# First raw Bass version of the layer: LayerNorm, the fp16-split polynomial and SiLU branches, and the ternary/int8 BitNet branch, on five engine programs with hand-placed semaphores

A Trainium2 kernel in raw Bass, reviewed for correctness before it was run.

## The reference

~~~python
import numpy as np
import jax
import jax.numpy as jnp
def _softmax(x, axis=-1):
    return jax.nn.softmax(x, axis=axis)
def _gelu(x):
    return jax.nn.gelu(x, approximate=True)
def _silu(x):
    return jax.nn.silu(x)
def _sigmoid(x):
    return jax.nn.sigmoid(x)
def _layernorm(x, axis=-1, eps=1e-05):
    m = jnp.mean(x, axis=axis, keepdims=True)
    v = jnp.var(x, axis=axis, keepdims=True)
    return (x - m) / jnp.sqrt(v + eps)
def _scatter_add(tgt, idx, src, axis=0):
    return tgt.at[idx].add(src)
def _segment_sum(src, seg, n):
    return jax.ops.segment_sum(src, seg, n)
kernel_name = 'mk_prb_d1_jaxref_r8_49486a'
def setup_inputs(seed: int=0):
    np.random.seed(seed)
    _w = jnp.asarray
    def _L0_attn_setup():
        import jax, jax.numpy as jnp
        import numpy as np
        B, T, H, S, F, G = (2, 256, 512, 128, 1248, 6)
        GRAD_ORDER_MIN = 4
        THD = 2.5
        key = jax.random.key(seed)
        ks = jax.random.split(key, 9)
        sc = 0.02
        hidden_states = jax.random.normal(ks[0], (B, T, H), jnp.float32)
        up_w = jax.random.normal(ks[1], (S, H), jnp.float32) * sc
        gate_w = jax.random.normal(ks[2], (S, H), jnp.float32) / np.sqrt(H)
        local_point = jax.random.normal(ks[3], (S,), jnp.float32)
        local_approx_output = jax.random.normal(ks[4], (H, S), jnp.float32) * sc
        fuse_weight = jax.random.normal(ks[5], (H, S, G), jnp.float32) * sc
        discount_factor = jnp.asarray(np.cumsum(np.log(np.arange(1, G + 1, dtype=np.float64))), jnp.float32)
        ffn_gate_w = jax.random.normal(ks[6], (F, H), jnp.float32) * sc
        ffn_up_w = jax.random.normal(ks[7], (F, H), jnp.float32) * sc
        ffn_down_w = jax.random.normal(ks[8], (H, F), jnp.float32) * sc
        return {'hidden_states': hidden_states, 'up_w': up_w, 'gate_w': gate_w, 'local_point': local_point, 'local_approx_output': local_approx_output, 'fuse_weight': fuse_weight, 'discount_factor': discount_factor, 'ffn_gate_w': ffn_gate_w, 'ffn_up_w': ffn_up_w, 'ffn_down_w': ffn_down_w}
    _L0_attn_in = _L0_attn_setup()
    def _L0_ffn_setup():
        import jax, jax.numpy as jnp
        import numpy as np
        import math
        SQRT7 = math.sqrt(7.0)
        EPS = 1e-05
        def int4_quant(x):
            beta = jnp.mean(jnp.abs(x), axis=-1, keepdims=True)
            x_q = jnp.clip(jnp.round(x * SQRT7 / (beta + EPS)), -8, 7)
            return x_q * (beta * SQRT7) / SQRT7
        def int8_quant(x):
            gamma = jnp.max(jnp.abs(x), axis=-1, keepdims=True)
            x_q = jnp.clip(jnp.round(x * 127.0 / (gamma + EPS)), -128, 127)
            return x_q * gamma / 127.0
        def bitlinear(x, w, scale):
            w_mean = jnp.mean(jnp.abs(w))
            w_q = jnp.clip(jnp.round(w / (w_mean + EPS)), -1.0, 1.0)
            w_eff = w_q * w_mean * scale
            return jnp.einsum('...i,oi->...o', x, w_eff)
        key = jax.random.key(seed)
        ks = jax.random.split(key, 4)
        H, I = (512, 1376)
        B, S = (2, 256)
        x = jax.random.normal(ks[0], (B, S, H), dtype=jnp.float32)
        w_gate = jax.random.uniform(ks[1], (I, H), jnp.float32, -1.0, 1.0) / np.sqrt(H)
        w_up = jax.random.uniform(ks[2], (I, H), jnp.float32, -1.0, 1.0) / np.sqrt(H)
        w_down = jax.random.uniform(ks[3], (H, I), jnp.float32, -1.0, 1.0) / np.sqrt(I)
        ones = jnp.ones((1,), jnp.float32)
        return {'x': x, 'w_gate': w_gate, 'w_up': w_up, 'w_down': w_down, 's_gate': ones, 's_up': ones, 's_down': ones}
    _L0_ffn_in = _L0_ffn_setup()
    _d = {'L0_attn_hidden_states': _L0_attn_in['hidden_states'], 'L0_attn_up_w': _L0_attn_in['up_w'], 'L0_attn_gate_w': _L0_attn_in['gate_w'], 'L0_attn_local_point': _L0_attn_in['local_point'], 'L0_attn_local_approx_output': _L0_attn_in['local_approx_output'], 'L0_attn_fuse_weight': _L0_attn_in['fuse_weight'], 'L0_attn_discount_factor': _L0_attn_in['discount_factor'], 'L0_attn_ffn_gate_w': _L0_attn_in['ffn_gate_w'], 'L0_attn_ffn_up_w': _L0_attn_in['ffn_up_w'], 'L0_attn_ffn_down_w': _L0_attn_in['ffn_down_w'], 'L0_ffn_w_gate': _L0_ffn_in['w_gate'], 'L0_ffn_w_up': _L0_ffn_in['w_up'], 'L0_ffn_w_down': _L0_ffn_in['w_down'], 'L0_ffn_s_gate': _L0_ffn_in['s_gate'], 'L0_ffn_s_up': _L0_ffn_in['s_up'], 'L0_ffn_s_down': _L0_ffn_in['s_down']}
    _x0 = _d['L0_attn_hidden_states']
    _d['L0_attn_hidden_states'] = jax.random.normal(jax.random.fold_in(jax.random.key(seed), 1), (2, 1024, 512), dtype=_x0.dtype)
    del _x0
    return _d
def reference(L0_attn_hidden_states, L0_attn_up_w, L0_attn_gate_w, L0_attn_local_point, L0_attn_local_approx_output, L0_attn_fuse_weight, L0_attn_discount_factor, L0_attn_ffn_gate_w, L0_attn_ffn_up_w, L0_attn_ffn_down_w, L0_ffn_w_gate, L0_ffn_w_up, L0_ffn_w_down, L0_ffn_s_gate, L0_ffn_s_up, L0_ffn_s_down):
    def _L0_attn_ref(hidden_states, up_w, gate_w, local_point, local_approx_output, fuse_weight, discount_factor, ffn_gate_w, ffn_up_w, ffn_down_w):
        import jax, jax.numpy as jnp
        import numpy as np
        B, T, H, S, F, G = (2, 256, 512, 128, 1248, 6)
        GRAD_ORDER_MIN = 4
        THD = 2.5
        approx_up = hidden_states @ up_w.T
        gate_pre = hidden_states @ gate_w.T
        delta = gate_pre - local_point
        neg_factor = jnp.where(delta > 0, 1.0, -1.0).astype(hidden_states.dtype)
        delta_abs = jnp.abs(delta)
        log_delta = jnp.log(delta_abs)
        keep = (delta_abs <= THD).astype(hidden_states.dtype)
        approx_out = approx_up @ local_approx_output.T
        for idx in range(G):
            m = idx + 1
            dterm = jnp.exp(log_delta * m - discount_factor[idx])
            if m % 2 == 1:
                dterm = dterm * neg_factor
            tmp = dterm * approx_up
            if m > GRAD_ORDER_MIN:
                tmp = tmp * keep
            approx_out = approx_out + tmp @ fuse_weight[:, :, idx].T
        ffn_out = jax.nn.silu(hidden_states @ ffn_gate_w.T) * (hidden_states @ ffn_up_w.T) @ ffn_down_w.T
        return approx_out + ffn_out
    def _L0_ffn_ref(x, w_gate, w_up, w_down, s_gate, s_up, s_down):
        import jax, jax.numpy as jnp
        import numpy as np
        import math
        SQRT7 = math.sqrt(7.0)
        EPS = 1e-05
        def int4_quant(x):
            beta = jnp.mean(jnp.abs(x), axis=-1, keepdims=True)
            x_q = jnp.clip(jnp.round(x * SQRT7 / (beta + EPS)), -8, 7)
            return x_q * (beta * SQRT7) / SQRT7
        def int8_quant(x):
            gamma = jnp.max(jnp.abs(x), axis=-1, keepdims=True)
            x_q = jnp.clip(jnp.round(x * 127.0 / (gamma + EPS)), -128, 127)
            return x_q * gamma / 127.0
        def bitlinear(x, w, scale):
            w_mean = jnp.mean(jnp.abs(w))
            w_q = jnp.clip(jnp.round(w / (w_mean + EPS)), -1.0, 1.0)
            w_eff = w_q * w_mean * scale
            return jnp.einsum('...i,oi->...o', x, w_eff)
        xq = int4_quant(x)
        gate = bitlinear(xq, w_gate, s_gate)
        up = bitlinear(xq, w_up, s_up)
        gate = jnp.square(jax.nn.relu(gate))
        inter = int8_quant(up * gate)
        return bitlinear(inter, w_down, s_down)
    x = L0_attn_hidden_states
    xn = _layernorm(x, axis=-1)
    x = x + _L0_attn_ref(xn, L0_attn_up_w, L0_attn_gate_w, L0_attn_local_point, L0_attn_local_approx_output, L0_attn_fuse_weight, L0_attn_discount_factor, L0_attn_ffn_gate_w, L0_attn_ffn_up_w, L0_attn_ffn_down_w) + _L0_ffn_ref(xn, L0_ffn_w_gate, L0_ffn_w_up, L0_ffn_w_down, L0_ffn_s_gate, L0_ffn_s_up, L0_ffn_s_down)
    return x
_drawn_inputs = setup_inputs
def setup_inputs(seed=0):
    import zlib
    import numpy as np
    out = dict(_drawn_inputs(seed))
    spreads = {}
    factors = {'L0_attn_local_approx_output': 2.74,
     'L0_attn_ffn_gate_w': 4.188,
     'L0_attn_ffn_up_w': 4.097,
     'L0_attn_ffn_down_w': 4.097}
    for name, (base, spread) in spreads.items():
        noise = np.random.default_rng([zlib.crc32(name.encode()), seed]).standard_normal(out[name].shape)
        drawn = base * np.exp(spread * noise) if base else spread * noise
        out[name] = jnp.asarray(drawn.astype(out[name].dtype))
    for name, factor in factors.items():
        out[name] = (out[name] * factor).astype(out[name].dtype)
    return out
~~~

## The kernel

A first version; none has passed the check yet.

The kernel processes 2048 tokens in four blocks of 512 and overlaps the next block's LayerNorm, int4 quantisation and transposes with the current block's down projections. The float branches use fp16 hi/lo pairs with weights scaled by 64, so three matmuls replace one fp32 product. The ternary branch runs exact small integers in bf16. Raw weights are staged in the slots of split weights, or in memory the main loop later uses for activations, so that everything stays resident in SBUF.

~~~python
import concourse.bass as bass
from concourse import mybir
from concourse.alu_op_type import AluOpType as ALU
from contextlib import ExitStack
ACT = mybir.ActivationFunctionType
F32 = mybir.dt.float32
F16 = mybir.dt.float16
BF16 = mybir.dt.bfloat16
AX_X = mybir.AxisListType.X
RADD = bass.bass_isa.ReduceOp.add
P = 128
MAGIC = 12582912.0
LN_EPS = 1e-5
Q_EPS = 1e-5
SQRT7 = 7.0 ** 0.5
THD = 2.5
WS = 64.0
RING = 3
def spans(n, step):
    return [(o, min(step, n - o)) for o in range(0, n, step)]
def bass_kernel(nc, x, w_s, w_f, w_f_tail, w_poly, w_down, w_bg, w_bu, w_bd, local_point, scal, ident, out):
    TOK, H = x.shape
    S = local_point.shape[0]
    G = w_poly.shape[1] // H - 1
    F = w_down.shape[0]
    I = w_bg.shape[1]
    BLK = 512
    NB = TOK // BLK
    TT = BLK // P
    KC = H // P
    F_TILES = spans(F, P)
    NF = len(F_TILES)
    I_CHUNKS = spans(I, P)
    NI = len(I_CHUNKS)
    B_COLS = spans(I, 512)
    NC = len(B_COLS)
    NM = G + 1
    D_UNITS = NM + NF
    assert S == P and BLK <= 512 and H == 512 and G == 6
    PER_BLOCK = 1 + NF + TT * NC + TT
    assert PER_BLOCK % RING == 0
    FIRST_D = PER_BLOCK - TT
    STEADY = [("S", 0)]
    for n in range(max(NF, TT * NC)):
        STEADY += [("F", n)] * (n < NF) + [("B", n)] * (n < TT * NC)
    FIRST = [("S", 0)] + [("F", n) for n in range(NF)] + [("B", n) for n in range(TT * NC)]
    FRONT = 9
    XN, XQ = 4, 9
    BIT = 9
    BIT_SCALE = 7
    ctx = ExitStack()
    with ctx:
        def sb(name, shape, dt):
            return ctx.enter_context(nc.sbuf_tensor(name, shape, dt))
        def sem(name):
            return ctx.enter_context(nc.semaphore(name))
        NS = 2
        WF = sb("w_sf_split", [P, NS + 2 * NF + 1, 1024], F16)
        WD = sb("w_d_split", [P, D_UNITS + 1, 1024], F16)
        WB = sb("w_bit", [P, 2, KC * I], BF16)
        WBD = sb("w_bit_down", [P, NI, H], BF16)
        REGION = sb("region", [P, I + TT * I // 2 + NI * P // 2 + 2 * H], F32)
        o = 0
        prod = REGION[:, o:o + I]
        o += I
        q8 = REGION[:, o:o + TT * I // 2].bitcast(BF16).rearrange("p (t i) -> p t i", t=TT)
        o += TT * I // 2
        q8T = REGION[:, o:o + NI * P // 2].bitcast(BF16).rearrange("p (c t) -> p c t", c=NI)
        o += NI * P // 2
        res = REGION[:, o:o + 2 * H].rearrange("p (s h) -> p s h", s=2)
        assert max(NI * H, KC * I) <= o + 2 * H
        raw_bd = REGION[:, 0:NI * H]
        raw_bu = REGION[:, 0:KC * I]
        raw_bg = WD[:, :, :].rearrange("p u c -> p (u c)")[:, 0:2 * KC * I].bitcast(F32)
        xT_hi = sb("xT_hi", [P, KC, BLK], F16)
        xT_lo = sb("xT_lo", [P, KC, BLK], F16)
        xqT = sb("xqT", [P, KC, BLK], BF16)
        xin = sb("xin", [P, 2, H], F32)
        xq = sb("xq", [P, 2, H], BF16)
        h_hi = sb("h_hi", [P, NF, BLK], F16)
        h_lo = sb("h_lo", [P, NF, BLK], F16)
        t_hi = sb("t_hi", [P, NM, BLK], F16)
        t_lo = sb("t_lo", [P, NM, BLK], F16)
        half = sb("act_half", [P, RING, 512], F32)
        h32 = sb("h32", [P, 2, BLK], F32)
        t32 = sb("t32", [P, 2, BLK], F32)
        delta = sb("delta", [P, BLK], F32)
        idf = sb("ident_f32", [P, P], F32)
        idb = sb("ident_bf16", [P, P], BF16)
        sc = sb("scalars", [P, 3 + G], F32)
        lp = sb("local_point", [P, 1], F32)
        st6 = sb("st6", [P, 6], F32)
        mv = sb("mean_var", [P, TT, 2], F32)
        ve = sb("var_eps", [P, TT], F32)
        rs = sb("rstd", [P, TT], F32)
        neghalf = sb("neg_half", [P, 1], F32)
        xabs = sb("x_abs_sum", [P, TT], F32)
        beta = sb("beta", [P, TT], F32)
        beta_e = sb("beta_eps", [P, TT], F32)
        rbeta = sb("r_beta", [P, TT], F32)
        b2 = sb("beta_sq", [P, 1], F32)
        cB = sb("prod_scale", [P, 1], F32)
        cBa = sb("prod_scale_abs", [P, 1], F32)
        pmax = sb("prod_max", [P, 1], F32)
        gam = sb("gamma", [P, 1], F32)
        game = sb("gamma_eps", [P, 1], F32)
        rgam = sb("r_gamma", [P, 1], F32)
        qs = sb("q_scale", [P, 1], F32)
        od = sb("out_scale", [P, TT], F32)
        expo = sb("expo", [P, G], F32)
        ratio = sb("ratio", [P, G], F32)
        wabs = sb("w_abs_sum", [P, 3], F32)
        wtail = sb("w_abs_tail", [P, 1], F32)
        wtot = sb("w_abs_total", [P, 3], F32)
        wmean = sb("w_mean", [P, 3], F32)
        wmean_e = sb("w_mean_eps", [P, 3], F32)
        rw = sb("r_w_mean", [P, 3], F32)
        wsc = sb("w_scale", [P, 3], F32)
        bankA = [ctx.enter_context(nc.psum_tensor(f"pair_a{n}", [P, 512], F32)) for n in range(RING)]
        bankB = [ctx.enter_context(nc.psum_tensor(f"pair_b{n}", [P, 512], F32)) for n in range(RING)]
        tpX = ctx.enter_context(nc.psum_tensor("tp_x", [P, 512], F32))
        tpQ = ctx.enter_context(nc.psum_tensor("tp_q", [P, 1024], BF16))
        NQ1 = 8
        tpX_b = tpX[:, :].bitcast(BF16)
        got_x = [sem(f"got_x{s}") for s in range(2)]
        got_res = [sem(f"got_res{s}") for s in range(2)]
        stored = [sem(f"stored{s}") for s in range(2)]
        got_small = sem("got_small")
        got_ws = sem("got_ws")
        got_wf = [sem(f"got_wf{j}") for j in range(NF)]
        got_bit = [sem(f"got_bit{n}") for n in range(3)]
        got_poly = sem("got_poly")
        got_wd = sem("got_wd")
        const_ready = sem("const_ready")
        expo_ready = sem("expo_ready")
        ratio_ready = sem("ratio_ready")
        front_v = sem("front_v")
        rstd_ready = sem("rstd_ready")
        xabs_ready = sem("xabs_ready")
        x_tp = sem("x_transposed")
        xhi_ready = sem("xhi_ready")
        xlo_ready = sem("xlo_ready")
        xqT_ready = sem("xqT_ready")
        w_hi = sem("w_hi")
        w_lo = sem("w_lo")
        bit_abs = sem("bit_abs")
        down_sum = sem("down_sum")
        bit_tot = sem("bit_tot")
        bit_mean = sem("bit_mean")
        bit_round = sem("bit_round")
        bit_clip = sem("bit_clip")
        pair_ready = sem("pair_ready")
        pair_free = sem("pair_free")
        relu_ready = sem("relu_ready")
        half_ready = sem("half_ready")
        term_ready = sem("term_ready")
        keep_v = sem("keep_v")
        t_hi_ready = sem("t_hi_ready")
        t_lo_ready = sem("t_lo_ready")
        h_hi_ready = sem("h_hi_ready")
        h_lo_ready = sem("h_lo_ready")
        bit_v = sem("bit_v")
        q8_round = sem("q8_round")
        q8_tp = sem("q8_transposed")
        q8T_ready = sem("q8T_ready")
        out_v = sem("out_v")
        def w_unit(t, u, part, lo=0, n=512):
            return t[:, u, 512 * part + lo:512 * part + lo + n]
        def raw_unit(t, u, n=512):
            return t[:, u + 1, :].bitcast(F32)[:, 0:n]
        S_UNITS = [(WF, u, 512, P) for u in range(NS)]
        F_UNITS = [(WF, NS + u, KC * F_TILES[u // 2][1], P) for u in range(2 * NF)]
        D_UNIT_K = [P] * NM + [n for _, n in F_TILES]
        D_UNITS_L = [(WD, u, H, D_UNIT_K[u]) for u in range(D_UNITS)]
        UNITS = S_UNITS + F_UNITS + D_UNITS_L
        U_F, U_D = len(S_UNITS), len(S_UNITS) + len(F_UNITS)
        PREP = {
            4: [("sum", 0)], 5: [("mean", 0), ("round", 0)], 6: [("clip", 0), ("sum", 1)],
            7: [("mean", 1), ("round", 1)], 8: [("clip", 1)], 9: [("sum", 2)], 10: [("mean", 2), ("round", 2)],
            11: [("clip", 2)],
        }
        for j in range(2, NF):
            PREP[j - 1] = [("split", U_F + 2 * j), ("split", U_F + 2 * j + 1)] + PREP.get(j - 1, [])
        for u in range(D_UNITS):
            PREP.setdefault(FIRST_D - 1 - (D_UNITS - 1 - u) // 2, []).append(("split", U_D + u))
        def no_prep(i):
            pass
        def unit_wait(eng, n):
            if n < U_F:
                eng.wait_ge(got_ws, 16)
            elif n < U_D:
                eng.wait_ge(got_wf[(n - U_F) // 2], 16)
            elif n < U_D + NM:
                eng.wait_ge(got_poly, 16)
            else:
                eng.wait_ge(got_wd, 32)
        BITS = [
            (raw_bd, WBD[:, :, :].rearrange("p c h -> p (c h)"), NI * H, I * H),
            (raw_bg, WB[:, 0, :], KC * I, I * H),
            (raw_bu, WB[:, 1, :], KC * I, I * H),
        ]
        BD_MAIN = (NI - 1) * H
        BD_TAIL = I_CHUNKS[-1][1]
        BIT_SCAL = [2, 0, 1]
        def parts(m):
            if m == 0:
                return [(slice(0, P), slice(0, BD_MAIN)), (slice(0, BD_TAIL), slice(BD_MAIN, NI * H))]
            return [(slice(0, P), slice(0, KC * I))]
        block = ctx.enter_context(nc.Block())
        @block.sync
        def _(sp):
            x_t = x.rearrange("(n p) h -> n p h", p=P)
            out_t = out.rearrange("(n p) h -> n p h", p=P)
            def load_x(n, s):
                sp.dma_start(xin[:, s, :], x_t[n, :, :]).then_inc(got_x[s], 16)
            def load_res(n, s):
                sp.dma_start(res[:, s, :], x_t[n, :, :]).then_inc(got_res[s], 16)
            load_x(0, 0)
            load_x(1, 1)
            sp.dma_start(idf[:, :], ident).then_inc(got_small, 16)
            sp.dma_start(sc[:, :], scal.partition_broadcast(P)).then_inc(got_small, 16)
            sp.dma_start(lp[:, :], local_point).then_inc(got_small, 16)
            sp.dma_start(WF[:, 1:NS + 1, :].rearrange("p u c -> p (u c)").bitcast(F32), w_s).then_inc(got_ws, 16)
            for j in range(2):
                sp.dma_start(WF[:, NS + 2 * j + 1:NS + 2 * j + 3, :].rearrange("p u c -> p (u c)").bitcast(F32),
                             w_f[:, 1024 * j:1024 * (j + 1)]).then_inc(got_wf[j], 16)
            for n in range(2, TT):
                sp.wait_ge(x_tp, n - 1)
                load_x(n, n % 2)
            for j in range(2, NF - 1):
                sp.dma_start(WF[:, NS + 2 * j + 1:NS + 2 * j + 3, :].rearrange("p u c -> p (u c)").bitcast(F32),
                             w_f[:, 1024 * j:1024 * (j + 1)]).then_inc(got_wf[j], 16)
            tail = KC * F_TILES[-1][1]
            sp.dma_start(WF[:, NS + 2 * NF - 1:NS + 2 * NF + 1, :].bitcast(F32)[:, :, 0:tail],
                         w_f_tail.rearrange("p (u c) -> p u c", u=2)).then_inc(got_wf[NF - 1], 16)
            sp.dma_start(raw_bd[:, 0:BD_MAIN].rearrange("p (c h) -> p c h", h=H),
                         w_bd[0:(NI - 1) * P, :].rearrange("(c p) h -> p c h", p=P)).then_inc(got_bit[0], 16)
            sp.dma_start(raw_bd[0:BD_TAIL, BD_MAIN:NI * H], w_bd[(NI - 1) * P:I, :]).then_inc(got_bit[0], 16)
            sp.dma_start(raw_bg.rearrange("p (k i) -> p k i", k=KC),
                         w_bg.rearrange("(k p) i -> p k i", p=P)).then_inc(got_bit[1], 16)
            sp.wait_ge(bit_clip, 2)
            sp.dma_start(raw_bu.rearrange("p (k i) -> p k i", k=KC),
                         w_bu.rearrange("(k p) i -> p k i", p=P)).then_inc(got_bit[2], 16)
            sp.wait_ge(bit_clip, 4)
            sp.dma_start(WD[:, 1:NM + 1, :].rearrange("p u c -> p (u c)").bitcast(F32), w_poly).then_inc(got_poly, 16)
            sp.dma_start(WD[:, NM + 1:D_UNITS, :].bitcast(F32),
                         w_down[0:(NF - 1) * P, :].rearrange("(c p) h -> p c h", p=P)).then_inc(got_wd, 16)
            sp.dma_start(WD[0:D_UNIT_K[-1], D_UNITS, :].bitcast(F32), w_down[(NF - 1) * P:F, :]).then_inc(got_wd, 16)
            sp.wait_ge(bit_clip, 6)
            load_res(0, 0)
            load_res(1, 1)
            def down(b, front):
                for t in range(TT):
                    n = b * TT + t
                    if front:
                        sp.wait_ge(x_tp, n + 3)
                        load_x(n + TT, t % 2)
                    sp.wait_ge(pair_free, PER_BLOCK * b + FIRST_D + t + 1)
                    sp.dma_start(out_t[n, :, :], res[:, t % 2, :]).then_inc(stored[t % 2], 16)
                    if front or t < TT - 2:
                        sp.wait_ge(stored[t % 2], 16 * (TT // 2) * b + 16 * (t // 2 + 1))
                        load_res(n + 2, t % 2)
            with sp.Fori(0, NB - 1) as b:
                down(b, True)
            down(NB - 1, False)
            for s in range(2):
                sp.wait_ge(stored[s], TOK // P // 2 * 16)
        @block.gpsimd
        def _(pool):
            pool.wait_ge(const_ready, 1)
            def rstd(n, t):
                pool.wait_ge(front_v, FRONT * n + 3)
                nc.gpsimd.tensor_tensor(rs[:, t:t + 1], ve[:, t:t + 1], neghalf[:, :], ALU.pow).then_inc(rstd_ready, 1)
            for t in range(TT):
                rstd(t, t)
            for m in range(3):
                if m == 0:
                    pool.wait_ge(down_sum, 1)
                else:
                    pool.wait_ge(bit_abs, m + 1)
                nc.gpsimd.partition_all_reduce(wtot[:, m:m + 1], wabs[:, m:m + 1], P, RADD).then_inc(bit_tot, 1)
            with pool.Fori(0, NB - 1) as b:
                for t in range(TT):
                    rstd((b + 1) * TT + t, t)
        @block.scalar
        def _(act):
            def front_abs(n, t):
                act.wait_ge(front_v, FRONT * n + XN)
                if not (isinstance(n, int) and n < 2):
                    act.wait_ge(x_tp, n - 1)
                nc.scalar.activation(xq[:, t % 2, :], xin[:, t % 2, :], ACT.Abs,
                                     accum_out=xabs[:, t:t + 1]).then_inc(xabs_ready, 1)
            def front_evac(n, t):
                act.wait_ge(x_tp, n + 1)
                nc.scalar.copy(xT_hi[:, :, P * t:P * (t + 1)],
                               tpX[:, :].rearrange("p (k t) -> p k t", k=KC)).then_inc(xhi_ready, 1)
                nc.scalar.copy(xqT[:, :, P * t:P * (t + 1)],
                               tpQ[:, 0:KC * P].rearrange("p (k t) -> p k t", k=KC)).then_inc(xqT_ready, 1)
            def split_hi(n):
                tensor, u, cols, rows = UNITS[n]
                unit_wait(act, n)
                if n not in (0, U_D):
                    act.wait_ge(w_lo, n)
                nc.scalar.mul(w_unit(tensor, u, 0, 0, cols)[0:rows, :], raw_unit(tensor, u, cols)[0:rows, :],
                              WS).then_inc(w_hi, 1)
            def bit_sum(m):
                raw, dst, _, _ = BITS[m]
                act.wait_ge(got_bit[m], 32 if m == 0 else 16)
                for k, (rows, cols) in enumerate(parts(m)):
                    to = wabs[:, m:m + 1] if k == 0 else wtail[rows, :]
                    last = nc.scalar.activation(dst[rows, cols], raw[rows, cols], ACT.Abs, accum_out=to)
                last.then_inc(bit_abs, 1)
            def bit_rounding(m):
                raw, _, _, _ = BITS[m]
                act.wait_ge(bit_mean, 3 * (m + 1))
                for rows, cols in parts(m):
                    last = nc.scalar.activation(raw[rows, cols], raw[rows, cols], ACT.Copy, bias=MAGIC,
                                                scale=rw[rows, m:m + 1])
                last.then_inc(bit_round, 1)
            def terms(b):
                for m in range(NM):
                    act.wait_ge(term_ready, NM * b + m + 1)
                    nc.scalar.copy(t_hi[:, m, :], t32[:, m % 2, :]).then_inc(t_hi_ready, 1)
            def f_gate(b, j, i):
                rows = F_TILES[j][1]
                act.wait_ge(pair_ready, PER_BLOCK * b + i + 1)
                nc.scalar.activation(half[0:rows, i % RING, 0:BLK], bankA[i % RING][0:rows, 0:BLK], ACT.Silu,
                                     scale=1.0 / WS).then_inc(half_ready, 1)
            def f_hi(b, j, i):
                rows = F_TILES[j][1]
                act.wait_ge(pair_free, PER_BLOCK * b + i + 1)
                nc.scalar.copy(h_hi[0:rows, j, :], h32[0:rows, j % 2, :]).then_inc(h_hi_ready, 1)
            def b_gate(b, n, i):
                c = n % NC
                cols = B_COLS[c][1]
                act.wait_ge(pair_ready, PER_BLOCK * b + i + 1)
                nc.scalar.activation(half[:, i % RING, 0:cols], bankA[i % RING][:, 0:cols], ACT.Relu,
                                     scale=wsc[:, 1:2]).then_inc(relu_ready, 1)
                act.wait_ge(relu_ready, TT * NC * b + n + 1)
                nc.scalar.activation(half[:, i % RING, 0:cols], half[:, i % RING, 0:cols],
                                     ACT.Square).then_inc(half_ready, 1)
            def b_round(b, t):
                act.wait_ge(bit_v, BIT * (b * TT + t) + BIT_SCALE)
                nc.scalar.activation(prod, prod, ACT.Copy, bias=MAGIC, scale=qs[:, 0:1]).then_inc(q8_round, 1)
            def up(b, order, prep):
                due = None
                for i, (kind, n) in enumerate(order):
                    prep(i)
                    if kind == "S":
                        terms(b)
                    elif kind == "F":
                        f_gate(b, n, i)
                        if due is not None:
                            b_round(b, due)
                            due = None
                        f_hi(b, n, i)
                    else:
                        if due is not None:
                            b_round(b, due)
                            due = None
                        b_gate(b, n, i)
                        if n % NC == NC - 1:
                            due = n // NC
                b_round(b, due)
            def down(b, front):
                for t in range(TT):
                    n = b * TT + t
                    act.wait_ge(q8_tp, n + 1)
                    nc.scalar.copy(q8T[:, 0:NQ1, :], tpX_b.rearrange("p (c t) -> p c t", t=P))
                    nc.scalar.copy(q8T[:, NQ1:NI - 1, :],
                                   tpQ[:, 0:(NI - 1 - NQ1) * P].rearrange("p (c t) -> p c t", t=P))
                    nc.scalar.copy(q8T[0:BD_TAIL, NI - 1, :],
                                   tpQ[0:BD_TAIL, (NI - 1 - NQ1) * P:(NI - NQ1) * P]).then_inc(q8T_ready, 1)
                    if front:
                        front_abs(n + TT, t)
                        front_evac(n + TT, t)
            act.wait_ge(expo_ready, 2)
            nc.scalar.activation(ratio[:, :], expo[:, :], ACT.Exp).then_inc(ratio_ready, 1)
            for n in range(U_F):
                split_hi(n)
            for t in range(TT):
                front_abs(t, t)
                front_evac(t, t)
            for n in range(U_F, U_F + 4):
                split_hi(n)
            def prep(i):
                for what, n in PREP.get(i, []):
                    if what == "split":
                        split_hi(n)
                    elif what == "sum":
                        bit_sum(n)
                    elif what == "round":
                        bit_rounding(n)
            up(0, FIRST, prep)
            with act.Fori(0, NB - 1) as b:
                down(b, True)
                up(b + 1, STEADY, no_prep)
            down(NB - 1, False)
        @block.vector
        def _(dve):
            def front(b, t):
                n = b * TT + t
                def step(k, ins):
                    ins.then_inc(front_v, 1)
                    dve.wait_ge(front_v, FRONT * n + k)
                one = slice(t, t + 1)
                xt = xin[:, t % 2, :]
                tmp = t32[:, t % 2, :]
                dve.wait_ge(got_x[t % 2], 16 * (TT // 2) * b + 16 * (t // 2 + 1))
                step(1, nc.vector.bn_stats(st6[:, :], xt))
                step(2, nc.vector.bn_aggr(mv[:, t, :], st6[:, :]))
                nc.vector.tensor_scalar_add(ve[:, one], mv[:, t, 1:2], LN_EPS).then_inc(front_v, 1)
                dve.wait_ge(rstd_ready, n + 1)
                nc.vector.tensor_scalar(xt, xt, mv[:, t, 0:1], rs[:, one], ALU.subtract,
                                        ALU.mult).then_inc(front_v, 1)
                dve.wait_ge(xabs_ready, n + 1)
                nc.vector.tensor_scalar_mul(beta[:, one], xabs[:, one], 1.0 / H)
                step(5, nc.vector.tensor_scalar(beta_e[:, one], xabs[:, one], 1.0 / H, Q_EPS, ALU.mult, ALU.add))
                step(6, nc.vector.reciprocal(rbeta[:, one], beta_e[:, one]))
                step(7, nc.vector.tensor_scalar(tmp, xt, rbeta[:, one], SQRT7, ALU.mult, ALU.mult))
                step(8, nc.vector.tensor_scalar(tmp, tmp, MAGIC, MAGIC - 8.0, ALU.add, ALU.max))
                nc.vector.tensor_scalar(xq[:, t % 2, :], tmp, MAGIC + 7.0, MAGIC, ALU.min,
                                        ALU.subtract).then_inc(front_v, 1)
            def front_evac(n, t):
                dve.wait_ge(xhi_ready, n + 1)
                part = xT_hi[:, :, P * t:P * (t + 1)]
                nc.vector.tensor_tensor(xT_lo[:, :, P * t:P * (t + 1)],
                                        tpX[:, :].rearrange("p (k t) -> p k t", k=KC), part,
                                        ALU.subtract).then_inc(xlo_ready, 1)
            def split_lo(n):
                tensor, u, cols, rows = UNITS[n]
                dve.wait_ge(w_hi, n + 1)
                nc.vector.scalar_tensor_tensor(w_unit(tensor, u, 1, 0, cols)[0:rows, :],
                                               raw_unit(tensor, u, cols)[0:rows, :], WS,
                                               w_unit(tensor, u, 0, 0, cols)[0:rows, :],
                                               ALU.mult, ALU.subtract).then_inc(w_lo, 1)
            def down_whole():
                dve.wait_ge(bit_abs, 1)
                nc.vector.tensor_tensor(wabs[0:BD_TAIL, 0:1], wabs[0:BD_TAIL, 0:1], wtail[0:BD_TAIL, :],
                                        ALU.add).then_inc(down_sum, 1)
            def bit_means(m):
                one = slice(m, m + 1)
                count = BITS[m][3]
                dve.wait_ge(bit_tot, m + 1)
                nc.vector.tensor_scalar_mul(wmean[:, one], wtot[:, one], 1.0 / count).then_inc(bit_mean, 1)
                nc.vector.tensor_scalar(wmean_e[:, one], wtot[:, one], 1.0 / count, Q_EPS, ALU.mult,
                                        ALU.add).then_inc(bit_mean, 1)
                dve.wait_ge(bit_mean, 3 * m + 2)
                nc.vector.tensor_tensor(wsc[:, one], wmean[:, one], sc[:, BIT_SCAL[m]:BIT_SCAL[m] + 1], ALU.mult)
                nc.vector.reciprocal(rw[:, one], wmean_e[:, one]).then_inc(bit_mean, 1)
            def bit_clipping(m):
                raw, dst, _, _ = BITS[m]
                dve.wait_ge(bit_round, m + 1)
                for rows, cols in parts(m):
                    last = nc.vector.tensor_scalar(raw[rows, cols], raw[rows, cols], MAGIC - 1.0, MAGIC + 1.0,
                                                   ALU.max, ALU.min)
                last.then_inc(bit_clip, 1)
                dve.wait_ge(bit_clip, 2 * m + 1)
                for rows, cols in parts(m):
                    last = nc.vector.tensor_scalar_sub(dst[rows, cols], raw[rows, cols], MAGIC)
                last.then_inc(bit_clip, 1)
            def terms(b, i):
                a, g = bankA[i % RING], bankB[i % RING]
                free = PER_BLOCK * b + i + 1
                def lo(m):
                    dve.wait_ge(t_hi_ready, NM * b + m + 1)
                    nc.vector.tensor_tensor(t_lo[:, m, :], t32[:, m % 2, :], t_hi[:, m, :],
                                            ALU.subtract).then_inc(t_lo_ready, 1)
                dve.wait_ge(pair_ready, free)
                nc.vector.tensor_scalar_mul(t32[:, 0, :], a[:, :], 1.0 / WS).then_inc(term_ready, 1)
                nc.vector.tensor_scalar(delta[:, :], g[:, :], 1.0 / WS, lp[:, 0:1], ALU.mult,
                                        ALU.subtract).then_inc(pair_free, 1)
                dve.wait_ge(pair_free, free)
                for m in range(1, NM):
                    if m == 5:
                        nc.vector.scalar_tensor_tensor(delta[:, :], delta[:, :], THD, delta[:, :], ALU.is_le,
                                                       ALU.mult).then_inc(keep_v, 1)
                        dve.wait_ge(keep_v, 2 * b + 1)
                        nc.vector.scalar_tensor_tensor(delta[:, :], delta[:, :], -THD, delta[:, :], ALU.is_ge,
                                                       ALU.mult).then_inc(keep_v, 1)
                        dve.wait_ge(keep_v, 2 * b + 2)
                    dve.wait_ge(term_ready, NM * b + m)
                    nc.vector.scalar_tensor_tensor(t32[:, m % 2, :], delta[:, :], ratio[:, m - 1:m],
                                                   t32[:, (m - 1) % 2, :], ALU.mult,
                                                   ALU.mult).then_inc(term_ready, 1)
                    lo(m - 1)
                lo(NM - 1)
            def f_product(b, j, i):
                rows = F_TILES[j][1]
                dve.wait_ge(half_ready, half_count(b, i))
                nc.vector.scalar_tensor_tensor(h32[0:rows, j % 2, :], bankB[i % RING][0:rows, :], 1.0 / WS,
                                               half[0:rows, i % RING, :], ALU.mult, ALU.mult).then_inc(pair_free, 1)
            def half_count(b, i):
                return (NF + TT * NC) * b + i
            def f_lo(b, j):
                rows = F_TILES[j][1]
                dve.wait_ge(h_hi_ready, NF * b + j + 1)
                nc.vector.tensor_tensor(h_lo[0:rows, j, :], h32[0:rows, j % 2, :], h_hi[0:rows, j, :],
                                        ALU.subtract).then_inc(h_lo_ready, 1)
            def b_product(b, n, i):
                o, cols = B_COLS[n % NC]
                dve.wait_ge(half_ready, half_count(b, i))
                nc.vector.tensor_tensor(prod[:, o:o + cols], bankB[i % RING][:, 0:cols],
                                        half[:, i % RING, 0:cols], ALU.mult).then_inc(pair_free, 1)
                if n % NC == NC - 1:
                    dve.wait_ge(pair_free, PER_BLOCK * b + i + 1)
                    b_scale(b, n // NC)
            def b_scale(b, t):
                def step(k, ins):
                    ins.then_inc(bit_v, 1)
                    dve.wait_ge(bit_v, BIT * (b * TT + t) + k)
                bt = beta[:, t:t + 1]
                nc.vector.tensor_tensor(b2[:, :], bt, bt, ALU.mult).then_inc(bit_v, 1)
                step(2, nc.vector.tensor_reduce(pmax[:, :], prod, AX_X, ALU.max, apply_absolute_value=True))
                step(3, nc.vector.scalar_tensor_tensor(cB[:, :], bt, wsc[:, 2:3], b2[:, :], ALU.mult, ALU.mult))
                step(4, nc.vector.scalar_tensor_tensor(cBa[:, :], cB[:, :], -1.0, cB[:, :], ALU.mult, ALU.max))
                nc.vector.tensor_tensor(gam[:, :], cBa[:, :], pmax[:, :], ALU.mult)
                step(5, nc.vector.tensor_scalar(game[:, :], cBa[:, :], pmax[:, :], Q_EPS, ALU.mult, ALU.add))
                nc.vector.tensor_scalar(od[:, t:t + 1], gam[:, :], 1.0 / 127.0, wsc[:, 0:1], ALU.mult, ALU.mult)
                step(6, nc.vector.reciprocal(rgam[:, :], game[:, :]))
                step(7, nc.vector.tensor_scalar(qs[:, :], rgam[:, :], 127.0, cB[:, :], ALU.mult, ALU.mult))
            def b_store(b, t):
                base = BIT * (b * TT + t)
                dve.wait_ge(q8_round, b * TT + t + 1)
                nc.vector.tensor_scalar(prod, prod, MAGIC - 128.0, MAGIC + 127.0, ALU.max,
                                        ALU.min).then_inc(bit_v, 1)
                dve.wait_ge(bit_v, base + 8)
                nc.vector.tensor_scalar_sub(q8[:, t, :], prod, MAGIC).then_inc(bit_v, 1)
            def up(b, order, prep):
                for i, (kind, n) in enumerate(order):
                    prep(i)
                    if kind == "S":
                        terms(b, i)
                    elif kind == "F":
                        f_product(b, n, i)
                        if n > 0:
                            f_lo(b, n - 1)
                    else:
                        if n % NC == 0 and n > 0:
                            b_store(b, n // NC - 1)
                        b_product(b, n, i)
                    if (kind, n) == ("F", NF - 1):
                        f_lo(b, n)
                b_store(b, TT - 1)
            def down(b, is_front):
                for t in range(TT):
                    n = b * TT + t
                    i = FIRST_D + t
                    if is_front:
                        front(b + 1, t)
                        front_evac(n + TT, t)
                    dve.wait_ge(got_res[t % 2], 16 * (TT // 2) * b + 16 * (t // 2 + 1))
                    dve.wait_ge(pair_ready, PER_BLOCK * b + i + 1)
                    nc.vector.scalar_tensor_tensor(res[:, t % 2, :], bankA[i % RING][:, :], 1.0 / WS,
                                                   res[:, t % 2, :], ALU.mult, ALU.add).then_inc(out_v, 1)
                    dve.wait_ge(out_v, n + 1)
                    nc.vector.scalar_tensor_tensor(res[:, t % 2, :], bankB[i % RING][:, :], od[:, t:t + 1],
                                                   res[:, t % 2, :], ALU.mult, ALU.add).then_inc(pair_free, 1)
            nc.vector.memset(neghalf[:, :], -0.5).then_inc(const_ready, 1)
            dve.wait_ge(got_small, 48)
            nc.vector.tensor_scalar_mul(expo[:, 0:1], sc[:, 3:4], -1.0).then_inc(expo_ready, 1)
            nc.vector.tensor_tensor(expo[:, 1:G], sc[:, 3:2 + G], sc[:, 4:3 + G], ALU.subtract).then_inc(expo_ready, 1)
            nc.vector.tensor_copy(idb[:, :], idf[:, :]).then_inc(const_ready, 1)
            for n in range(U_F):
                split_lo(n)
            for t in range(TT):
                front(0, t)
                front_evac(t, t)
            for n in range(U_F, U_F + 4):
                split_lo(n)
            dve.wait_ge(ratio_ready, 1)
            def prep(i):
                for what, n in PREP.get(i, []):
                    if what == "split":
                        split_lo(n)
                    elif what == "sum" and n == 0:
                        down_whole()
                    elif what == "mean":
                        bit_means(n)
                    elif what == "clip":
                        bit_clipping(n)
            up(0, FIRST, prep)
            with dve.Fori(0, NB - 1) as b:
                down(b, True)
                up(b + 1, STEADY, no_prep)
            down(NB - 1, False)
        @block.tensor
        def _(pe):
            def split_product(bank, w, xx, ks, last_of_all=True, first=True):
                for k in ks:
                    for wp, xp in ((0, 0), (0, 1), (1, 0)):
                        ins = nc.tensor.matmul(bank, w(wp, k), xx(xp, k),
                                               start=(first and k == ks[0] and (wp, xp) == (0, 0)),
                                               stop=(last_of_all and k == ks[-1] and wp == 1))
                return ins
            def xT(part, k):
                return (xT_lo if part else xT_hi)[:, k, :]
            def free(b, i):
                if not (isinstance(b, int) and PER_BLOCK * b + i < RING):
                    pe.wait_ge(pair_free, PER_BLOCK * b + i - RING + 1)
            def front_transposes(b, t):
                n = b * TT + t
                pe.wait_ge(front_v, FRONT * n + XQ)
                if not (isinstance(n, int) and n == 0):
                    pe.wait_ge(xlo_ready, n)
                    pe.wait_ge(xqT_ready, n)
                for k in range(KC):
                    nc.tensor.transpose(tpX[:, P * k:P * (k + 1)], xin[:, t % 2, P * k:P * (k + 1)], idf[:, :])
                for k in range(KC):
                    ins = nc.tensor.transpose(tpQ[:, P * k:P * (k + 1)], xq[:, t % 2, P * k:P * (k + 1)], idb[:, :])
                ins.then_inc(x_tp, 1)
            def s_pair(b, i):
                free(b, i)
                pe.wait_ge(xlo_ready, TT * (b + 1))
                pe.wait_ge(w_lo, U_F)
                split_product(bankA[i % RING][:, :], lambda q, k: w_unit(WF, 0, q, P * k, P), xT, range(KC))
                split_product(bankB[i % RING][:, :], lambda q, k: w_unit(WF, 1, q, P * k, P), xT,
                              range(KC)).then_inc(pair_ready, 1)
            def f_pair(b, j, i, first_use):
                n = F_TILES[j][1]
                free(b, i)
                if first_use:
                    pe.wait_ge(w_lo, U_F + 2 * j + 2)
                split_product(bankA[i % RING][0:n, :], lambda q, k: w_unit(WF, NS + 2 * j, q, n * k, n), xT, range(KC))
                split_product(bankB[i % RING][0:n, :], lambda q, k: w_unit(WF, NS + 2 * j + 1, q, n * k, n), xT,
                              range(KC)).then_inc(pair_ready, 1)
            def b_pair(b, m, i, first_use):
                t = m // NC
                o, n = B_COLS[m % NC]
                free(b, i)
                if m == 0:
                    pe.wait_ge(xqT_ready, TT * (b + 1))
                    if first_use:
                        pe.wait_ge(bit_clip, 6)
                for side, bank in ((0, bankA[i % RING]), (1, bankB[i % RING])):
                    for k in range(KC):
                        ins = nc.tensor.matmul(bank[:, 0:n], xqT[:, k, P * t:P * (t + 1)],
                                               WB[:, side, I * k + o:I * k + o + n],
                                               start=(k == 0), stop=(k == KC - 1))
                ins.then_inc(pair_ready, 1)
            def up(b, order, first_use):
                for i, (kind, n) in enumerate(order):
                    if kind == "S":
                        s_pair(b, i)
                    elif kind == "F":
                        f_pair(b, n, i, first_use)
                    else:
                        b_pair(b, n, i, first_use)
            def down(b, front):
                for t in range(TT):
                    n = b * TT + t
                    i = FIRST_D + t
                    pe.wait_ge(bit_v, BIT * n + BIT)
                    if front:
                        pe.wait_ge(xlo_ready, n + TT)
                        pe.wait_ge(xqT_ready, n + TT)
                    for c, (o, kk) in enumerate(I_CHUNKS):
                        to = tpX_b[0:kk, P * c:P * (c + 1)] if c < NQ1 else tpQ[0:kk, P * (c - NQ1):P * (c - NQ1 + 1)]
                        ins = nc.tensor.transpose(to, q8[:, t, o:o + kk], idb[:, :])
                    ins.then_inc(q8_tp, 1)
                    free(b, i)
                    tok = slice(P * t, P * (t + 1))
                    def act_part(q, u):
                        if u < NM:
                            return (t_lo if q else t_hi)[:, u, tok]
                        kk = F_TILES[u - NM][1]
                        return (h_lo if q else h_hi)[0:kk, u - NM, tok]
                    def w_part(q, u):
                        return w_unit(WD, u, q)[0:D_UNIT_K[u], :]
                    if t == 0:
                        pe.wait_ge(t_lo_ready, NM * (b + 1))
                        pe.wait_ge(w_lo, U_D + NM)
                    bank = bankA[i % RING][:, :]
                    split_product(bank, act_part, w_part, range(NM), last_of_all=False)
                    if t == 0:
                        pe.wait_ge(h_lo_ready, NF * (b + 1))
                        pe.wait_ge(w_lo, U_D + D_UNITS)
                    split_product(bank, act_part, w_part, range(NM, D_UNITS), first=False)
                    pe.wait_ge(q8T_ready, n + 1)
                    if front:
                        front_transposes(b + 1, t)
                    for c, (o, kk) in enumerate(I_CHUNKS):
                        ins = nc.tensor.matmul(bankB[i % RING][:, :], q8T[0:kk, c, :], WBD[0:kk, c, :],
                                               start=(c == 0), stop=(c == NI - 1))
                    ins.then_inc(pair_ready, 1)
            pe.wait_ge(const_ready, 2)
            for t in range(TT):
                front_transposes(0, t)
            up(0, FIRST, True)
            with pe.Fori(0, NB - 1) as b:
                down(b, True)
                up(b + 1, STEADY, False)
            down(NB - 1, False)
def kernel(**inputs):
    import numpy as np
    import concourse.bacc as bacc
    from concourse.bass_utils import run_bass_kernel_spmd
    def get(name):
        return np.asarray(inputs["L0_" + name])
    x = get("attn_hidden_states")
    B, T, H = x.shape
    KC = H // P
    def chunked(w):
        return w.T.reshape(KC, P, w.shape[0]).transpose(1, 0, 2)
    def flat(*parts):
        return np.ascontiguousarray(np.concatenate([a.reshape(a.shape[0], -1) for a in parts], axis=1))
    gate, up = chunked(get("attn_ffn_gate_w")), chunked(get("attn_ffn_up_w"))
    F = gate.shape[2]
    whole = F // P * P
    fuse = get("attn_fuse_weight")
    arrays = {
        "x": np.ascontiguousarray(x.reshape(B * T, H)),
        "w_s": flat(chunked(get("attn_up_w")), chunked(get("attn_gate_w"))),
        "w_f": flat(*[w[:, :, o:o + P] for o in range(0, whole, P) for w in (gate, up)]),
        "w_f_tail": flat(gate[:, :, whole:], up[:, :, whole:]),
        "w_poly": flat(get("attn_local_approx_output").T, fuse.transpose(1, 2, 0)),
        "w_down": np.ascontiguousarray(get("attn_ffn_down_w").T),
        "w_bg": np.ascontiguousarray(get("ffn_w_gate").T),
        "w_bu": np.ascontiguousarray(get("ffn_w_up").T),
        "w_bd": np.ascontiguousarray(get("ffn_w_down").T),
        "local_point": np.ascontiguousarray(get("attn_local_point").reshape(-1, 1)),
        "scal": np.concatenate([get("ffn_s_gate"), get("ffn_s_up"), get("ffn_s_down"),
                                get("attn_discount_factor")]),
        "ident": np.eye(P, dtype=np.float32),
    }
    nc = bacc.Bacc("TRN2", target_bir_lowering=False, num_devices=1)
    arrays = {"in_" + n: a for n, a in arrays.items()}
    args = [nc.dram_tensor(n, a.shape, mybir.dt.from_np(a.dtype), kind="ExternalInput").ap()
            for n, a in arrays.items()]
    args.append(nc.dram_tensor("y", (B * T, H), F32, kind="ExternalOutput").ap())
    bass_kernel(nc, *args)
    r = run_bass_kernel_spmd(nc, [arrays], core_ids=[0])
    return r.results[0]["y"].reshape(B, T, H)
~~~

## The check

The check is the build for the chip, then a run in the instruction-level simulator with its race detector on. The run must end, and the outputs must be finite and agree with the reference within bounds. The ways it can end:

A. it passes
B. a data race: two accesses to the same memory (SBUF, PSUM or DRAM) that nothing orders, a PSUM bank conflict among them
C. a semaphore race: a wait that different increments can meet, or an increment or clear that is not ordered with a wait and can change what the wait sees
D. deadlock or hang: instructions wait on each other for ever, whether the build finds the cycle, the simulator stops, or the run times out
E. NaN or inf turns up in an output or on the way
F. wrong values: finite, but they differ from the reference by more than the check allows
G. a read of memory that was never written or still holds another tile's data, or an access out of bounds
H. the build refuses the kernel: no space, an operand or instruction that the hardware rules do not allow, or a check of the builder such as low-precision accumulation
I. the chip stops the program with an error

## The review, before the run

Sizes: NB=4, TT=4, NF=10, NI=11, NC=3, NM=7, D_UNITS=17, PER_BLOCK=27, FIRST_D=23. 27 % 3 = 0, so `i % RING` stays consistent across blocks.

**PSUM ring.** PE waits `pair_free >= 27b+i-2` before item i, so item i-3 is consumed. Every S, F, B and D item raises `pair_free` exactly once. ACT reads only bankA of F and B items. DVE reads bankB there, and it frees the pair after waiting on `half_ready`. `half_count` is 22b+i; S raises nothing and items 1..22 raise one each. The `half` slot is protected because `pair_ready(i+3)` implies `pair_free(i)`.

**tpX/tpQ.** ACT reads tpX, then `xhi_ready` lets DVE read it, while ACT moves on to tpQ. The q8 transposes wait for `xlo_ready` and `xqT_ready >= n+TT`. The front transposes follow `q8T_ready >= n+1`. In the last block `s_pair` and `b_pair` already waited for all 16 tiles. The Trainium skill's PSUM page treats concurrent engines on one bank as an error; none is found. All eight banks are used exactly.

**Weight staging.** Unit u is written to slot u and its raw copy sits in slot u+1. `split_hi(n)` waits `w_lo >= n`, so raw u-1 is dead. The exception at U_D is covered: `got_poly` is issued only after `bit_clip >= 4`, when raw_bg (slots 0–10) is finished. raw_bu follows `bit_clip >= 2`. `load_res` follows 6. `prod` is first written at item 11, after B0's wait for `bit_clip >= 6`. The tail has 96 rows and 384 columns and is sliced so everywhere.

**PREP order.** Splits for F_j come at item j-1, and F_j is item j+1. sum/mean/round/clip run at 4–11, and B0 waits `bit_clip >= 6`. SP needs `bit_clip` 2 from item 6 before got_bit[2] is needed at item 9. D splits fall at 14–22. No cycle found.

**Same-engine dependencies.** `front_v` rises nine times per tile and `bit_v` nine. `beta`, `gam` and `od` have no increment of their own, but each precedes an awaited step. `wsc` reaches DVE through `bit_mean`, ACT and `bit_round`. `delta` waits on `pair_free` and `keep_v`; `res` waits on `out_v`; relu before square waits on `relu_ready`.

**Reuse.** `t32` also serves as front scratch, but `lo(NM-1)` has waited for ACT's final copy. `h32` is freed by `f_lo(j-1)` before `f_product(j+1)`. xin slot reload waits `x_tp >= n+3`, meaning tile n+2 is transposed. xq waits `x_tp >= n-1`. qs and prod are rewritten only after `q8_round`. q8, t_hi and h_hi are rewritten only after a later `pair_ready`.

**DMA counts.** got_small is awaited at 48, got_wd at 32, got_bit[0] at 32. Each new got_x, got_res or stored transfer is issued after the previous one was awaited. Final `stored` is 8×16 = 128. Dynamic tile indices end at 15 for x and 13 for res inside the loop.

**Circular waits in `down`.** PE's front transposes wait for DVE `front`, which waits for ACT's Abs. That Abs follows ACT's q8 evacuation, which PE's q8 transposes release earlier. DVE waits for the D pair only after `front_evac`. This closes.

**Numerics.** The ratios give delta^m/m!, and sign is carried by multiplication. Masking delta at m=5 zeroes terms 5 and 6. Terms stay near a few hundred, within fp16. cB=beta³·wsc[2], qs and od match the reference. BIT_SCAL [2,0,1] fits the order down, gate, up. The magic constant is exact at unit spacing, so only rare rounding flips remain.

**Least trust: the SBUF budget.** Large tensors total 211072 bytes per partition. 29 small ones at 32 bytes each, one taking 64, add 960, giving 212032. The SBUF page gives about 208 KiB usable, 212992, so roughly 960 bytes remain for builder constants. Next come operand forms: gpsimd `ALU.pow`, Copy with an AP scale and immediate bias, and the bf16 view of tpX as a transpose target. The ScalarE page supports Copy-style affine operands, and 2-byte transposes into aligned PSUM words are legal.

Chances: A 64%, B 7%, C 4%, D 4%, E 2%, F 7%, G 2%, H 9%, I 1%.

Forecast: A

## The result

The version failed with a data race.

~~~text
RaceCondition: Single-core race (core 0)
WRITE(t32) without proper synchronization with prior op READ(t32) which is DVE instruction #58, but this WRITE is only synchronized with DVE instructions through #57.
Prior Instruction I-948 : DVE TensorTensor wait:S[t_hi_ready]>=1 out=[dt.float16@t_lo_set:[[3584, 128], [1, 512]]] in=[dt.float32@t32_set:[[1024, 128], [1, 512]], dt.float16@t_hi_set:[[3584, 128], [1, 512]]] op=AluOpType.subtract  update:S[t_lo_ready]++1
Current Instruction I-950 : DVE TensorScalarPtr wait:S[term_ready]>=2 out=[dt.float32@t32_set:[[1024, 128], [1, 512]]] in=[dt.float32@delta_set:[[512, 128], [1, 512]], dt.float32@ratio_set+1:[[6, 128], [1, 1]], dt.float32@t32_set+512:[[1024, 128], [1, 512]]] op0=AluOpType.mult reverse0=False op1=AluOpType.mult reverse1=False apply_transpose=False is_tensor_scalar_addr=False is_scalar_tensor_tensor=True is_tensor_tensor_scan=False negate_second_output=False  update:S[term_ready]++1
~~~

## The repair

A later version passed the same check. Against the failing version:

~~~diff
--- before.py
+++ after.py
@@ -90,6 +90,7 @@
         sc = sb("scalars", [P, 3 + G], F32)
         lp = sb("local_point", [P, 1], F32)
         st6 = sb("st6", [P, 6], F32)
+        unused = sb("unused", [P, 1], F32)
         mv = sb("mean_var", [P, TT, 2], F32)
         ve = sb("var_eps", [P, TT], F32)
         rs = sb("rstd", [P, TT], F32)
@@ -408,6 +409,7 @@
                 tmp = t32[:, t % 2, :]
                 dve.wait_ge(got_x[t % 2], 16 * (TT // 2) * b + 16 * (t // 2 + 1))
                 step(1, nc.vector.bn_stats(st6[:, :], xt))
+                nc.vector.memset(unused[:, :], 0.0)
                 step(2, nc.vector.bn_aggr(mv[:, t, :], st6[:, :]))
                 nc.vector.tensor_scalar_add(ve[:, one], mv[:, t, 1:2], LN_EPS).then_inc(front_v, 1)
                 dve.wait_ge(rstd_ready, n + 1)
@@ -473,6 +475,7 @@
                 dve.wait_ge(pair_free, free)
                 for m in range(1, NM):
                     if m == 5:
+                        dve.wait_ge(term_ready, NM * b + m)
                         nc.vector.scalar_tensor_tensor(delta[:, :], delta[:, :], THD, delta[:, :], ALU.is_le,
                                                        ALU.mult).then_inc(keep_v, 1)
                         dve.wait_ge(keep_v, 2 * b + 1)
@@ -480,6 +483,8 @@
                                                        ALU.mult).then_inc(keep_v, 1)
                         dve.wait_ge(keep_v, 2 * b + 2)
                     dve.wait_ge(term_ready, NM * b + m)
+                    if m >= 2:
+                        dve.wait_ge(t_lo_ready, NM * b + m - 1)
                     nc.vector.scalar_tensor_tensor(t32[:, m % 2, :], delta[:, :], ratio[:, m - 1:m],
                                                    t32[:, (m - 1) % 2, :], ALU.mult,
                                                    ALU.mult).then_inc(term_ready, 1)
@@ -488,6 +493,8 @@
             def f_product(b, j, i):
                 rows = F_TILES[j][1]
                 dve.wait_ge(half_ready, half_count(b, i))
+                if j >= 2:
+                    dve.wait_ge(h_lo_ready, NF * b + j - 1)
                 nc.vector.scalar_tensor_tensor(h32[0:rows, j % 2, :], bankB[i % RING][0:rows, :], 1.0 / WS,
                                                half[0:rows, i % RING, :], ALU.mult, ALU.mult).then_inc(pair_free, 1)
             def half_count(b, i):
@@ -538,6 +545,7 @@
                     else:
                         if n % NC == 0 and n > 0:
                             b_store(b, n // NC - 1)
+                            dve.wait_ge(bit_v, BIT * (b * TT + n // NC))
                         b_product(b, n, i)
                     if (kind, n) == ("F", NF - 1):
                         f_lo(b, n)
~~~

## Which parts matter

Each of these was run through the same check:

- the repair without its part at lines 411 to 411 (from `step(2, nc.vector.bn_aggr(mv[:, t, :], st6[:, :]))`) of the failing version: passed the check
- the repair without its part at lines 476 to 476 (from `nc.vector.scalar_tensor_tensor(delta[:, :], delta[:, :], THD, delta[:,`) of the failing version: passed the check
- only the part of the repair at lines 483 to 483 (from `nc.vector.scalar_tensor_tensor(t32[:, m % 2, :], delta[:, :], ratio[:,`) of the failing version: failed with a data race ("RaceCondition: Single-core race (core 0) / WRITE(h32) without proper synchronization with prior op READ(h32) which is DVE instruction #117, but this WRITE is only synchronized with DVE instructions through #116. / Prior Instruction I-1065 : DVE TensorTensor wait:S[h_hi_ready]>=7 out=[dt.float16@h_lo_set+3072:[[5120, 128], [1, 512]]] in=[dt.float32@h32_set:[[1024, 128], [1, 512]], dt.float16@h_hi_set+3072:[[5120, 128], [1, 512]]] op=AluOpType.subtract  update:S[h_lo_ready]++1")
- the repair without its part at lines 491 to 491 (from `nc.vector.scalar_tensor_tensor(h32[0:rows, j % 2, :], bankB[i % RING][`) of the failing version: failed with a data race ("RaceCondition: Single-core race (core 0) / WRITE(h32) without proper synchronization with prior op READ(h32) which is DVE instruction #121, but this WRITE is only synchronized with DVE instructions through #120. / Prior Instruction I-1070 : DVE TensorTensor wait:S[h_hi_ready]>=7 out=[dt.float16@h_lo_set+3072:[[5120, 128], [1, 512]]] in=[dt.float32@h32_set:[[1024, 128], [1, 512]], dt.float16@h_hi_set+3072:[[5120, 128], [1, 512]]] op=AluOpType.subtract  update:S[h_lo_ready]++1")
- the repair without its part at lines 541 to 541 (from `b_product(b, n, i)`) of the failing version: failed with a data race ("RaceCondition: Single-core race (core 0) / WRITE(region) without proper synchronization with prior op READ(region) which is DVE instruction #147, but this WRITE is only synchronized with DVE instructions through #146. / Prior Instruction I-1126 : DVE TensorScalarPtr wait:S[bit_v]>=8 out=[dt.bfloat16@region_set+2752:[[11712, 128], [1, 1376]]] in=[dt.float32@region_set:[[5856, 128], [1, 1376]], 12582912] op0=AluOpType.subtract reverse0=False op1=AluOpType.bypass reverse1=False apply_transpose=False is_tensor_scalar_addr=False is_scalar_tensor_tensor=False ")
- only the part of the repair at lines 93 to 93 (from `mv = sb("mean_var", [P, TT, 2], F32)`) of the failing version: failed with a data race, as before

## Why

`terms` alternates between two `t32` slots. Trip m of `for m in range(1, NM):` writes slot `m % 2` and then calls `lo(m - 1)`. Two trips later, the same slot is written again. Its last DVE reader is `lo(m-2)`, which is the DVE instruction issued just before that write (except at m=5, where the two `delta` masks stand between).

The message matches block 0:
- The prior instruction waits for `t_hi_ready`>=1 and updates `t_lo_ready`. That is `lo(0)`, reading slot 0.
- The current instruction waits for `term_ready`>=2, takes `ratio_set+1` and writes `t32` at offset 0. That is m=2, writing slot 0.
- `dve.wait_ge(term_ready, NM * b + m)` covers DVE's work no further than the m=1 product, which was issued before `lo(0)`. This fits "through #57" for a read that is #58.

`lo` signals its completion on `t_lo_ready`. In the failing version only PE waits on that semaphore, so nothing tells DVE before the m=2 write that its own read has finished. This is a write-after-read on one engine.

Two more places have the same shape, and the runs of parts show both:
- **`h32`.** With only the `t32` wait added, the check fails on a read that waits for `h_hi_ready`>=7 and writes `h_lo` at +3072 = 6×512. That is `f_lo(6)` of block 0. The next write of that slot is `f_product(8)`, at item 9 of `FIRST`. `f_product(2)` to `f_product(7)` sit at items 3–8, where `prep` places `split_lo` instructions before the product. `PREP[9]` is only `("sum", 2)`, for which DVE emits nothing, so at item 9 read and write are adjacent.
- **`prod`.** Without the wait at line 541 the check fails on a read that waits for `bit_v`>=8 and writes the first q8 tile. That is the second instruction of `b_store(0, 0)`. The message is cut before the writer, but by the code the next write of `prod` is `b_product` for n=3.

Three lines of the repair remove the fault, and they order the accesses rather than hide them:
- `dve.wait_ge(t_lo_ready, NM * b + m - 1)`: the count after `lo(m-2)` is 7b+m-1.
- `dve.wait_ge(h_lo_ready, NF * b + j - 1)`: the count after `f_lo(j-2)` is 10b+j-1.
- `dve.wait_ge(bit_v, BIT * (b * TT + n // NC))`: the count once the previous tile's ninth increment has landed.

Each waits on the semaphore the reader already raised. The first is shown to work because, alone, it moves the failure on to `h32`. The other two are each shown to be needed.

The `memset` of `unused` and the `term_ready` wait at m=5 are each not needed for the pass: the repair passes with either one left out. The declaration of `unused` alone changes nothing. `bn_aggr` was already ordered by `step(1, ...)`. Leaving out both extras together was not run.

The pass without the m=5 wait says something about the checker. There, `delta` is overwritten after the m=4 product read it, no semaphore covers that product, and `lo(3)` stands between. In every reported race, "through" is one less than the reader's number, and by the code the reader comes immediately before the writer. Why the overwrite of `delta` was not reported is left open. The checker's rule itself is not shown.

## On a chip

Not settled: no run on a chip is shown. The Trainium skill's VectorE page ("VectorE: DVE Perf Modes") measures stale data for an unsynchronised read after a write between consecutive DVE instructions and says the drain is no data-visibility fence, but it reports nothing for a write after a read. Harm would need the later write to overtake the earlier instruction's read, and nothing shown establishes that.

## The review in hindsight

The review cleared all three places, each on an argument that does not show a wait for the last DVE reader's completion.

"`h32` is freed by `f_lo(j-1)` before `f_product(j+1)`" names the right pair but takes DVE program order as the ordering. It did not ask which wait makes `f_lo`'s completion known to DVE. For `t32` it offered "`lo(NM-1)` has waited for ACT's final copy", which covers ACT's reads before the reuse as front scratch, but not the DVE read in `lo(m-2)` inside the loop. "qs and prod are rewritten only after `q8_round`" stops at ACT's rounding. `b_store` starts after `q8_round` and reads `prod` twice more.

Its "Same-engine dependencies" paragraph follows produced values to their consumers and does not name the DVE reads in `lo`, `f_lo` or `b_store`.

The code showed the gap. `t_lo_ready` and `h_lo_ready` are raised by DVE and waited on only in the tensor program. In `terms`, `lo(m - 1)` closes one trip, and, except at m=5, the next trip opens with a wait on `term_ready` alone. Elsewhere the `step` helpers make DVE wait on its own semaphore, so the absence stood out. B was given 7%.

## What to carry to other kernels

In hand-synchronised code, list for every reused slot its last reader on each engine, including the engine that will overwrite it, and find the wait or explicit drain that covers that reader's completion. A wait on an earlier instruction's semaphore does not cover a read issued after it. Check alternating buffers trip by trip: here `h32` was reported only at `f_product(8)`, where `prep` put no DVE work between the read and the write. After one such race, search for the same shape elsewhere, since curing `t32` alone only moved the failure to `h32`.
